# A change to a kernel

A Trainium2 kernel in Tile for eight cores. Each change is traced through the code before it is run; then its result is given, and at the end why.

## The inputs

From the reference program:

~~~python
kernel_name = 'mk_adaln_ffn_d1_seqx_r8_82b808'
~~~

The reference program's inputs, by name, type and shape, before any split over the cores:

~~~text
x: bfloat16 [128, 32, 256]
cond_2048: bfloat16 [128, 256]
L0_cond_W_emb: bfloat16 [256, 512]
L0_cond_b_emb: bfloat16 [512]
L0_cond_g_norm: bfloat16 [256]
L0_cond_W_qkv: bfloat16 [256, 768]
L0_cond_g_q: bfloat16 [16]
L0_cond_g_k: bfloat16 [16]
L0_cond_W_out: bfloat16 [256, 256]
L0_ffn_ln1_w: bfloat16 [256]
L0_ffn_ln2_w: bfloat16 [256]
L0_ffn_Wq: bfloat16 [256, 256]
L0_ffn_Wk: bfloat16 [256, 256]
L0_ffn_Wv: bfloat16 [256, 256]
L0_ffn_Wo: bfloat16 [256, 256]
L0_ffn_A: bfloat16 [256, 16]
L0_ffn_B: bfloat16 [16, 1024]
L0_ffn_W_in_base: bfloat16 [1024, 256]
L0_ffn_W_up_base: bfloat16 [1024, 256]
L0_ffn_W_down: bfloat16 [256, 1024]
~~~

## The kernel

This version passes the check below. Parts that the changes do not touch are left out, as marked.

~~~python
# ... lines 1 to 6 stand in the diff
ET = mybir.EngineType
BF = mybir.dt.bfloat16
F32 = mybir.dt.float32
NG = 2
LEAD = 4000
def input_shard_spec():
    return {
# ... lines 14 to 16 left out
class Bank:
    def __init__(self, cls, dt):
        self.cls, self.dt, self.slot, self.t, self.left = cls, dt, None, None, 0
class Op:
    def __init__(self, eng, dur, fn, deps, banks):
        self.eng, self.dur, self.fn, self.deps, self.banks = eng, dur, fn, deps, banks
        self.tail, self.start, self.end, self.users, self.alt = 0, None, None, [], []
# ... lines 24 to 30 stand in the diff
            wr, rd = self.last.setdefault(k, ([], []))
            if isinstance(k, Bank):
                deps += wr + rd
                banks.append(k)
            else:
                deps += wr
        for k in w:
            wr, rd = self.last.setdefault(k, ([], []))
            deps += wr + rd
            if isinstance(k, Bank) and k not in banks:
                banks.append(k)
        o = Op(eng, dur, fn, list(dict.fromkeys(deps)), banks)
        o.bonus = self.bonus
        for k in r:
            if k not in w:
                self.last[k][1].append(o)
        for k in w:
            if isinstance(k, Bank) or k in r:
                self.last[k] = ([o], [])
            else:
                self.last[k] = (self.last[k][0] + [o], [])
        for b in banks:
            b.left += 1
        self.ops.append(o)
        return o
    def schedule(self, free, slots):
        for o in self.ops:
            for d in o.deps:
                d.users.append(o)
        for o in reversed(self.ops):
            o.tail = o.dur + max((u.tail + (self.HOP[o.eng] if u.eng != o.eng else 0) for u in o.users), default=0)
        pool = {c: {s: 0 for s in ss} for c, ss in slots.items()}
        todo, order = list(self.ops), []
        while todo:
            ready = {}
            for o in todo:
                if any(d.end is None for d in o.deps):
                    continue
                base, ok = 0, True
                for b in o.banks:
                    if b.slot is None:
                        if not pool[b.cls]:
                            ok = False
                            break
                        base = max(base, min(pool[b.cls].values()))
                if not ok:
                    continue
# ... lines 78 to 83 stand in the diff
            picks = []
            for e, c in ready.items():
                lo = min(z[0] for z in c)
                picks.append(max((z for z in c if z[0] <= lo + self.slack), key=lambda z: (z[1].tail + z[1].bonus, -z[0])))
            t, o, o.eng, o.dur, o.fn = min(picks, key=lambda z: z[0])
            for b in o.banks:
                if b.slot is None:
                    b.slot = min(pool[b.cls], key=lambda s: pool[b.cls][s])
                    del pool[b.cls][b.slot]
            o.start, o.end = t, t + o.dur
            free[o.eng] = o.end
            for b in o.banks:
                b.left -= 1
                if b.left == 0:
                    pool[b.cls][b.slot] = o.end + self.HOP[o.eng]
# ... lines 99 to 105 stand in the diff
            for b in o.banks:
                if b.slot in busy:
                    lo, hi = span.get(b, (o.start, 0))
# ... lines 109 to 128 stand in the diff
    T = 512
    NT = 4 // NG
    GT = T // NG
    NB = 16 // NG
    with tc.sbuf_pool(name="cst", bufs=1) as cst, tc.psum_pool(name="ps", bufs=1) as ps, \
            tc.manual_schedule(engines={ET.Pool, ET.PE, ET.Activation, ET.DVE}):
        pl = Plan()
        def sb(shape, dt=BF, name=None):
# ... lines 137 to 144 stand in the diff
            return pl.op("DVE", dur, fn, r, w)
        def pool(dur, fn, r, w):
# ... lines 147 to 153 stand in the diff
        bembT = sb([128, 4], name="bembT")
        gnormT = sb([128, 2], name="gnormT")
        wqkv = sb([128, 2, 768], name="wqkv")
        gq = sb([128, 16], name="gq")
        gk = sb([128, 16], name="gk")
        wout = sb([128, 2, 256], name="wout")
# ... lines 160 to 166 stand in the diff
        wvT = sb([128, 2, 256], name="wvT")
        winT = sb([128, 2, 1024], name="winT")
        wupT = sb([128, 2, 1024], name="wupT")
        wdnT = sb([128, 8, 256], name="wdnT")
        def ck(ap):
# ... lines 172 to 178 stand in the diff
        strip = sb([128, 152], name="strip")
        nc.vector.memset(ones[:], 1.0)
        nc.vector.memset(epst[:], 1e-6)
        nc.vector.memset(zer[:], 0.0)
        nc.vector.memset(strip[:], 0.0)
# ... lines 184 to 194 stand in the diff
        nc.sync.dma_start(out=gk[:], in_=I["L0_cond_g_k"][:].unsqueeze(0).to_broadcast([128, 16]))
        nc.sync.dma_start(out=wout[:], in_=ck(I["L0_cond_W_out"][:, :]))
        with nc.allow_non_contiguous_dma("tiny"):
# ... lines 198 to 210 stand in the diff
        ident = sb([128, 128], name="ident")
# ... lines 212 to 217 stand in the diff
        ln1f = sb([128, 2], F32, name="ln1f")
# ... lines 219 to 225 stand in the diff
            nc.gpsimd.affine_select(out=hb[:], in_=ones[:, 0:8], pattern=[[-16, 8]], compare_op=ALU.is_ge,
                                    fill=0.0, base=0, channel_multiplier=1)
            nc.gpsimd.affine_select(out=strip[:, 24:32], in_=hb[:], pattern=[[16, 8]], compare_op=ALU.is_ge,
                                    fill=0.0, base=15, channel_multiplier=-1)
# ... lines 230 to 237 stand in the diff
            nc.vector.tensor_tensor(out=selT[:, 0:16, :], in0=selT[:, 0:16, :], in1=gqk[:].unsqueeze(1).to_broadcast([128, 16, 16]), op=ALU.mult)
        dve(430, k_gqk, ("gq", "selT"), ("selT",))
        def k_mask():
            for j in range(4):
                p = slice(32 * j, 32 * j + 32)
                nc.gpsimd.affine_select(out=maskC[p, :], in_=zer[p, :], pattern=[[-1, 32]], compare_op=ALU.is_ge,
                                        fill=-1e30, base=0, channel_multiplier=1)
        def k_vbd(g):
            nc.gpsimd.memset(vbd[g][:], 0.0)
# ... lines 247 to 253 stand in the diff
        pool(762, k_wout, ("wout", "ident"), ("wout",))
        def k_ln():
            nc.gpsimd.tensor_copy(out=ln1f[:], in_=ln1[:])
# ... lines 257 to 262 stand in the diff
                for o in range(2):
                    mm(bk.t[:, 128 * c:128 * c + 128], wo[:, o, 128 * c:128 * c + 128], a_sb[:, o, :], start=(c == 0 and o == 0), stop=(o == 1))
        woa_ops = lambda: (pe(260, k_woA, ("wo", "a"), (bk,)),
                           dve(331, lambda: nc.vector.tensor_copy(out=woA[:].rearrange("p c r -> p (c r)"), in_=bk.t[:, 0:256]), (bk,), ("woA",)))
        ssT = sb([128, 4, 16], F32, name="ssT")
        GT_ = sb([128, 2, 16], F32, name="GT_")
        shT = sb([128, 2, 16], name="shT")
        bT, bS = bank(dt=BF), bank()
        def f():
            for c in range(2):
                nc.tensor.transpose(bT.t[:, 16 * c:16 * c + 16], cond_sb[:, 128 * c:128 * c + 128], ident[0:16, 0:16])
        pe(130, f, ("cond", "ident"), (bT,))
        dve(81, lambda: nc.vector.tensor_copy(out=condT[:, :, 0:16], in_=bT.t[:, 0:32].rearrange("p (c b) -> p c b", c=2)), (bT,), ("condT",))
        def f():
            for k in range(4):
                for c in range(2):
                    mm(bS.t[:, 16 * k:16 * k + 16], wemb[:, c, 128 * k:128 * k + 128], condT[:, c, :], start=(k == 0 and c == 0), stop=(c == 1))
        pe(300, f, ("condT", "wemb"), (bS,))
        def f():
            nc.vector.tensor_tensor(out=ssT[:], in0=bS.t[:, 0:64].rearrange("p (k b) -> p k b", k=4), in1=bembT[:].unsqueeze(2).to_broadcast([128, 4, 16]), op=ALU.add)
            nc.vector.scalar_tensor_tensor(out=GT_[:], in0=ssT[:, 0:2, :], scalar=1.0, in1=gnormT[:].unsqueeze(2).to_broadcast([128, 2, 16]), op0=ALU.add, op1=ALU.mult)
            nc.vector.tensor_copy(out=shT[:], in_=ssT[:, 2:4, :])
        dve(330, f, (bS, "bemb"), ("GT", "shT"))
        mine = [sb([128, 256], name=f"mine{q}") for q in range(4)]
        every = [sb([128, 8, 256], name=f"every{q}") for q in range(4)]
        def rstd(nm, rows, cols, dst, src, n, r, w):
            lnv = sb([rows, cols], F32, name="ln" + nm)
            act(cols, lambda: nc.scalar.activation(out=lnv[:], in_=src(), func=AF.Ln, scale=1.0 / n, bias=epst[0:rows, :]), r + ("ones", "tab0"), (nm + "ln",), 120)
# ... lines 291 to 306 stand in the diff
            o = act(cols, lambda: nc.scalar.activation(out=dst(), in_=src(), func=AF.Copy, **kw), r, w)
            if scale is None:
                o.alt.append(("DVE", 60 + (0.53 if lowp else 1.06) * cols, lambda: nc.vector.tensor_copy(out=dst(), in_=src())))
            else:
                o.alt.append(("DVE", 60 + 1.06 * cols, lambda: nc.vector.tensor_scalar(out=dst(), in0=src(), scalar1=scale, scalar2=None, op0=ALU.mult)))
        XT = {}
        def s_xn(g):
            ssq = sb([128, NT], F32, name=f"ssx{g}")
            r = sb([128, NT], F32, name=f"rx{g}")
# ... lines 316 to 323 stand in the diff
                dve(163, lambda t=t: nc.vector.tensor_scalar(out=dg[:, t, :], in0=ident[:], scalar1=r[:, t:t + 1], scalar2=None, op0=ALU.mult),
                    (f"rx{g}", "ident"), (f"dgx{g}",))
            u = sb([128, 2, GT], name=f"ux{g}")
            xnT = sb([128, 2, GT], name=f"xnT{g}")
            bs = slice(g * NB, g * NB + NB)
            cs = 512 // GT
            for c0 in range(0, 2, cs):
                p = bank()
                def f(c0=c0, p=p):
                    for c in range(cs):
                        for t in range(NT):
                            o = GT * c + 128 * t
                            mm(p.t[:, o:o + 128], x_sb[:, g * NT + t, 128 * (c0 + c):128 * (c0 + c) + 128], dg[:, t, :], start=(c == 0 and t == 0), stop=True)
                pe(4 * 66, f, (xk, f"dgx{g}"), (p,))
# ... lines 338 to 341 left out
            add = lambda e: e.tensor_tensor(out=xnT[:].rearrange("p c (b s) -> p c b s", s=32), in0=u[:].rearrange("p c (b s) -> p c b s", s=32),
                                            in1=shT[:, :, bs].unsqueeze(3).to_broadcast([128, 2, NB, 32]), op=ALU.add)
            if g == 0:
                dve(602 * 2 // cs, lambda: add(nc.vector), (f"ux{g}", "shT"), (f"xnT{g}",))
            else:
                pool(1105 * 2 // cs, lambda: add(nc.gpsimd), (f"ux{g}", "shT"), (f"xnT{g}",))
            XT[g] = xnT
        def proj_V(g, xT, xk, w, wk, off, nm):
            v = sb([128, NB, 4, 16], name=f"v{nm}{g}")
            for u in range(0, NB, 8):
                p = bank()
                n = min(8, NB - u)
                def f(u=u, p=p, n=n):
                    for c in range(2):
                        for b in range(n):
                            for he in range(4):
# ... lines 358 to 364 stand in the diff
                pool(30 + 65 * NB, lambda row=row, he=he: nc.gpsimd.tensor_copy(out=vbd[g][row, :, :, he, 0:16], in_=v[row]),
# ... lines 366 to 375 stand in the diff
            kq = sb([128, 4, GT], name=f"kq{g}")
            sq = sb([128, 4, GT], name=f"sq{g}")
            st = 512 // GT
            for o, i in ((256, 0), (0, 2)):
                for j in range(0, 2, st):
                    a, b = i + j, i + j + min(st, 2)
                    p = pair_T(xT, (xk,), wqkv, "wqkv", o + 128 * j)
                    k2 = kq[:, a:b, :]
                    s2 = sq[:, a:b, :]
                    act(512, lambda s2=s2, p=p: nc.scalar.activation(out=s2.rearrange("p i t -> p (i t)"), in_=p.t[:], func=AF.Square), (p, "tab0"), (f"sq{g}",))
                    copyA(lambda k2=k2: k2.rearrange("p i t -> p (i t)"), lambda p=p: p.t[:], (p,), (f"kq{g}{a}",))
            pm = bank()
            def f():
                for i in range(4):
                    mm(pm.t[:, 0:GT], strip[:, 24 - 8 * i:152 - 8 * i], sq[:, i, :], start=(i == 0), stop=(i == 3))
# ... lines 391 to 394 left out
            kbd = sb([128, 2, NB, 4, 32], name=f"kbdA{g}")
            kn = sb([128, 2, GT], name=f"kn{g}")
            qT = sb([128, 2, GT], name=f"qTA{g}")
            for i in range(0, 4, st):
                p = bank()
                def f(p=p, i=i):
                    for j in range(st):
                        mm(p.t[:, GT * j:GT * j + GT], selT[:, 8 * (i + j):8 * (i + j) + 8, :].rearrange("p h d -> p (h d)"), r[:], start=(j == 0), stop=True)
                pe(512 * C, f, (f"rqk{g}", "selT"), (p,))
                dst = (kn, qT)[i // 2]
# ... lines 405 to 410 left out
        def s_qkvB(g):
            x1, xk = X1[g]
            kbd = sb([128, 2, NB, 4, 32], name=f"kbdB{g}")
            kn = sb([128, 2, GT], name=f"knB{g}")
            qT = sb([128, 2, GT], name=f"qTB{g}")
# ... lines 416 to 426 left out
        def s_attn(g, causal):
            nm = "B" if causal else "A"
            kbd, qT = KQ[nm, g]
            v = vbd[g]
            S = [bank("a") for rb in range(2)]
            def f():
                for t in range(NT):
                    for hf in range(2):
                        for q4 in range(4):
                            for rb in range(2):
                                b, row, off = 4 * t + q4, slice(64 * rb, 64 * rb + 64), 256 * t + 128 * hf
                                mm(S[rb].t[32 * q4:32 * q4 + 32, off:off + 128], qT[row, hf, 32 * b:32 * b + 32],
                                   kbd[row, hf, b, :, :].rearrange("p x k -> p (x k)"), start=(t == 0 and hf == 0), stop=False)
                if causal:
# ... lines 441 to 447 stand in the diff
            for rb in range(2):
                dve(60 + 1.06 * W, lambda rb=rb: nc.vector.tensor_reduce(out=ms[rb][:], in_=S[rb].t[:, 0:W].rearrange("p (x k) -> p x k", k=32), op=ALU.max, axis=AX.X),
                    (S[rb],), (f"m{nm}{g}{rb}",))
                pe(W * C, lambda rb=rb: mm(S[rb].t[:, 0:W], negid[:], ms[rb][:].unsqueeze(2).to_broadcast([128, 8 * NT, 32]), start=False, stop=True),
                   (f"m{nm}{g}{rb}", "negid"), (S[rb],))
                act(W, lambda rb=rb: nc.scalar.activation(out=P[rb][:].rearrange("p t h j -> p (t h j)"), in_=S[rb].t[:, 0:W], func=AF.Exp),
                    (S[rb], "tab0"), (f"p{nm}{g}{rb}",))
                p = bank(dt=BF)
                def f(rb=rb, p=p):
                    for t in range(NT):
                        for hf in range(2):
                            o = 256 * t + 128 * hf
                            nc.tensor.transpose(p.t[:, o:o + 128], P[rb][:, t, hf, :], ident[:])
                pe(2 * NT * 66, f, (f"p{nm}{g}{rb}", "ident"), (p,))
                dst = PT[:].rearrange("p t (h r) j -> p r t h j", r=2)[:, rb]
                src = lambda p=p: p.t[:, 0:W].rearrange("p (t h j) -> p t h j", t=NT, h=2)
                copyA(lambda dst=dst: dst, src, (p,), (f"pt{nm}{g}",), W, lowp=True)
            osb = sb([128, NT, 256], name=f"o{nm}{g}")
            for t in range(NT):
                p = bank()
                def f(t=t, p=p):
                    for q in range(4):
                        for q4 in range(4):
# ... lines 471 to 477 stand in the diff
                    nc.vector.reciprocal(rd[:], ov[:, :, 16])
                    nc.vector.tensor_tensor(out=osb[:, t, :].rearrange("p (x d) -> p x d", d=16), in0=ov[:, :, 0:16],
                                            in1=rd[:].unsqueeze(2).to_broadcast([128, 16, 16]), op=ALU.mult)
                dve(530, f, (p,), (f"o{nm}{g}",))
            p = bank(dt=BF)
            def f():
                for c in range(2):
                    for t in range(NT):
                        nc.tensor.transpose(p.t[:, GT * c + 128 * t:GT * c + 128 * t + 128],
                                            osb[:, t, 128 * c:128 * c + 128], ident[:])
            pe(2 * NT * 66, f, (f"o{nm}{g}", "ident"), (p,))
            oT = sb([128, 2, GT], name=f"oT{nm}{g}")
            copyA(lambda: oT[:].rearrange("p c t -> p (c t)"), lambda: p.t[:, 0:2 * GT], (p,), (f"oT{nm}{g}",), 2 * GT, lowp=True)
            OT[nm, g] = oT
        X1, X2, XY = {}, {}, {}
        def s_outA(g):
            oT = OT["A", g]
            y = sb([128, NT, 256], name=f"y{g}")
            ssq = sb([128, NT], F32, name=f"ssy{g}")
            for t in range(NT):
                p = bank()
                def f(t=t, p=p):
                    for c in range(2):
                        mm(p.t[:, 0:256], oT[:, c, 128 * t:128 * t + 128], wout[:, c, :], start=(c == 0), stop=(c == 1))
                pe(512 * C, f, (f"oTA{g}", "wout"), (p,))
                junk = sb([128, 256], name=f"jy{g}{t}")
# ... lines 504 to 514 left out
            x1, x2 = sb([128, 2, GT], name=f"x1{g}"), sb([128, 2, GT], name=f"x2{g}")
            for c in range(2):
                p = bank()
                def f(c=c, p=p):
                    for t in range(NT):
                        mm(p.t[:, 128 * t:128 * t + 128], y[:, t, 128 * c:128 * c + 128], dg[:, t, :], start=(t == 0), stop=True)
# ... lines 521 to 523 left out
                    ("DVE", 60 + 1.3 * GT, lambda: nc.vector.tensor_scalar(out=x1[:, c, :], in0=p.t[:, 0:GT], scalar1=ln1f[:, c:c + 1], scalar2=None, op0=ALU.mult)))
                o2 = lambda c=c, p=p: dve(60 + 1.3 * GT, lambda: nc.vector.tensor_scalar(out=x2[:, c, :], in0=p.t[:, 0:GT], scalar1=ln2f[:, c:c + 1], scalar2=None, op0=ALU.mult),
                                          (p, "lnf"), (f"x2{g}",)).alt.append(
                    ("ACT", 55 + 0.83 * GT + 94, lambda: nc.scalar.activation(out=x2[:, c, :], in_=p.t[:, 0:GT], func=AF.Copy, scale=ln2f[:, c:c + 1])))
                for q in ((o1, o2), (o2, o1))[c]:
                    q()
            X1[g], X2[g] = (x1, (f"x1{g}",)), (x2, (f"x2{g}",))
            xy = sb([128, NT, 256], name=f"xy{g}")
            pool(30 + 1.05 * 512 * NT, lambda: nc.gpsimd.tensor_tensor(out=xy[:], in0=x_sb[:, g * NT:g * NT + NT, :], in1=y[:], op=ALU.add), (f"y{g}", f"x{g * NT // 2}"), (f"xy{g}",))
            XY[g] = xy
        UP = {}
        n2 = 512 // GT
        def s_up(g):
            x2, xk = X2[g]
            up = sb([128, 8, GT], name=f"up{g}")
            for j in range(0, 8, n2):
                p = pair_T(x2, xk, wupT, "wup", 128 * j)
                copyA(lambda j=j: up[:, j:j + n2, :].rearrange("p i t -> p (i t)"), lambda p=p: p.t[:], (p,), (f"up{g}{j}",))
# ... lines 542 to 578 stand in the diff
        def each(f, *a):
            for g in R:
                pl.bonus = (NG - 1 - g) * LEAD
                f(g, *a)
            pl.bonus = 0
        each(s_xn)
        each(s_qkvA)
        each(s_attn, False)
        woa_ops()
        each(s_outA)
        each(s_qkvB)
        each(s_up)
# ... lines 591 to 612 stand in the diff
            if cc is None and o.start >= open_at:
                cm = tc.collective(replica_groups=[list(range(8))], shared_outs=[e[:] for e in every], sems=4)
                cc = cm.__enter__()
# ... lines 616 to 629 stand in the diff
~~~

## The check

Each version is built for the chip and then run in the instruction-level simulator with its race detector on. The run must end, and the outputs must be finite and agree with the reference within bounds. A version can fail by a data race, a semaphore race, a deadlock, NaN or inf, wrong values, a read of memory that it has not written, or a refusal by the build. The simulator fills memory that was never written with NaN and refuses most reads of bytes that still belong to an earlier tile. Tile gives a tile its slot at its first write; tiles of one tag take their slots in the order in which the code first writes them, while other ready work may be reordered; a deadlock over slots is found when the kernel is built.

## Change 1, to the kernel above

~~~diff
--- before.py
+++ after.py
@@ -1,6 +1,7 @@
 import heapq
 from concourse import mybir
-import concourse.bass as bass
+from concourse.libnrt import PhysicalAddress
+from concourse.replica_groups import get_dma_mask_from_physical, logical_to_physical_core_id
 AF = mybir.ActivationFunctionType
 ALU = mybir.AluOpType
 AX = mybir.AxisListType
@@ -24,7 +25,7 @@
 class Plan:
     HOP = {"PE": 200, "ACT": 150, "DVE": 150, "POOL": 200}
     def __init__(self):
-        self.ops, self.last, self.bonus, self.slack = [], {}, 0, 120
+        self.ops, self.last, self.bonus, self.slack, self.warm = [], {}, 0, 120, 13700
     def op(self, eng, dur, fn, r=(), w=()):
         deps, banks = [], []
         for k in r:
@@ -78,6 +79,8 @@
                 cand = []
                 for eng, dur, fn in [(o.eng, o.dur, o.fn)] + o.alt:
                     t = max([base, free.get(eng, 0)] + [d.end + (self.HOP[d.eng] if d.eng != eng else 0) for d in o.deps])
+                    if eng == "PE" and t < self.warm:
+                        dur *= 1.63
                     cand.append((t + dur, t, eng, dur, fn))
                 _, t, eng, dur, fn = min(cand, key=lambda z: z[0])
                 ready.setdefault(eng, []).append((t, o, eng, dur, fn))
@@ -99,7 +102,8 @@
             order.append(o)
             todo.remove(o)
         return order
-    def fill_pe(self, order, begin, slots, fn, share, cost):
+    def fill_pe(self, order, begin, slots, fn):
+        TICK, NEED = 3413.3, 3700
         busy = {s: [] for s in slots}
         span = {}
         for o in order:
@@ -109,20 +113,36 @@
                     span[b] = (lo, max(hi, o.end + self.HOP[o.eng]))
         for b, (lo, hi) in span.items():
             busy[b.slot].append((lo, hi))
-        t, new = begin, []
+        t, gaps, have = begin, [], {}
         for o in [o for o in order if o.eng == "PE"]:
-            gap = o.start - t
-            n = int((gap - 100) * share(t) / cost(t))
-            if n > 0:
-                for s in slots:
-                    if all(hi <= t or lo >= o.start for lo, hi in busy[s]):
+            while o.start - t > 150:
+                e = min(o.start, (int(t / TICK) + 1) * TICK)
+                free = [s for s in slots if all(hi <= t or lo >= e for lo, hi in busy[s])]
+                if free and e - t > 150:
+                    gaps.append((t, e, max(free, key=lambda s: min([lo for lo, hi in busy[s] if lo >= e], default=1e9)), e < o.start))
+                t = e
+            k = int((o.start + o.end) / 2 / TICK)
+            have[k] = have.get(k, 0) + o.cols
+            t = o.end
+        new, hold = [], {}
+        for k in sorted({int((a + e) / 2 / TICK) for a, e, s, z in gaps}):
+            mine = [g for g in gaps if int((g[0] + g[1]) / 2 / TICK) == k]
+            cold = self.warm > k * TICK + 100
+            rate = 0.85 if cold else 0.52
+            room = sum(e - a - (0 if z else 60) for a, e, s, z in mine) / rate
+            lack = NEED * (1.2 if cold else 1) - have.get(k, 0)
+            f = 1.0 if k < 6 else min(1.0, lack / room) if lack > 0 else 0
+            for a, e, s, z in mine:
+                n = int((e - a - (0 if z else 60)) / rate * f / 256 + (0.95 if cold else 0.2 if k < 5 else 0.5))
+                if n > 0:
+                    b, past = hold.get(s, (None, 0))
+                    if b is None or any(past <= lo < a for lo, hi in busy[s]):
                         b = Bank("b", F32)
                         b.slot = s
-                        d = Op("PE", 0, lambda b=b, n=n: fn(b, n), [], [b])
-                        d.start = d.end = t + 1
-                        new.append(d)
-                        break
-            t = o.end
+                    hold[s] = b, e
+                    d = Op("PE", 0, lambda b=b, n=n: fn(b, n), [], [b])
+                    d.start = d.end = a + 1
+                    new.append(d)
         return order + new
 def kernel(tc, ins, outs):
     nc = tc.nc
@@ -137,8 +157,11 @@
             return cst.tile(shape, dt, name=name)
         def bank(cls="b", dt=F32):
             return Bank(cls, dt)
-        def pe(dur, fn, r, w):
-            return pl.op("PE", dur + 40, fn, r, w)
+        C = 0.51
+        def pe(dur, fn, r, w, cols=None):
+            o = pl.op("PE", dur + 8, fn, r, w)
+            o.cols = dur / C if cols is None else cols
+            return o
         def act(cols, fn, r, w, extra=0):
             return pl.op("ACT", 55 + 0.83 * cols + extra, fn, r, w)
         def dve(dur, fn, r, w):
@@ -147,7 +170,6 @@
             return pl.op("POOL", dur, fn, r, w)
         def mm(*a, **k):
             nc.tensor.matmul(*a, skip_group_check=True, **k)
-        C = 0.51
         x_sb = sb([128, 4, 256], name="x_sb")
         cond_sb = sb([16, 256], name="cond_sb")
         wemb = sb([128, 2, 512], name="wemb")
@@ -160,7 +182,9 @@
         ln1 = sb([128, 2], name="ln1")
         ln2 = sb([128, 2], name="ln2")
         wo = sb([128, 2, 256], name="wo")
+        a16 = sb([128, 2, 16], name="a16")
         a_sb = sb([128, 2, 128], name="a_sb")
+        b4 = sb([128, 256], name="b4")
         b_sb = sb([128, 1024], name="b_sb")
         wqT = sb([128, 2, 256], name="wqT")
         wkT = sb([128, 2, 256], name="wkT")
@@ -172,7 +196,6 @@
             return ap.rearrange("(c p) f -> p c f", p=128)
         I = ins
         xv = I["x"][:, :, :].flatten_outer_dims().rearrange("(t p) d -> p t d", p=128)
-        nc.scalar.preload_act_table_set("natural_log_exp_and_others")
         ones = sb([128, 512], name="ones")
         epst = sb([128, 1], F32, name="epst")
         zer = sb([128, 32], name="zer")
@@ -184,11 +207,12 @@
         nc.vector.memset(a_sb[:], 0.0)
         nc.vector.memset(b_sb[:], 0.0)
         nc.scalar.dma_start(out=cond_sb[:], in_=I["cond_2048"][:, :])
+        nc.scalar.preload_act_table_set("natural_log_exp_and_others")
         nc.sync.dma_start(out=x_sb[:, 0:2, :], in_=xv[:, 0:2, :])
-        nc.scalar.dma_start(out=wemb[:], in_=ck(I["L0_cond_W_emb"][:, :]))
+        nc.sync.dma_start(out=wemb[:], in_=ck(I["L0_cond_W_emb"][:, :]))
         with nc.allow_non_contiguous_dma("tiny"):
-            nc.sync.dma_start(out=bembT[:], in_=I["L0_cond_b_emb"][:].rearrange("(c p) -> p c", p=128))
-            nc.sync.dma_start(out=gnormT[:], in_=I["L0_cond_g_norm"][:].rearrange("(c p) -> p c", p=128))
+            nc.scalar.dma_start(out=bembT[:], in_=I["L0_cond_b_emb"][:].rearrange("(c p) -> p c", p=128))
+            nc.scalar.dma_start(out=gnormT[:], in_=I["L0_cond_g_norm"][:].rearrange("(c p) -> p c", p=128))
         nc.sync.dma_start(out=x_sb[:, 2:4, :], in_=xv[:, 2:4, :])
         nc.sync.dma_start(out=wqkv[:], in_=ck(I["L0_cond_W_qkv"][:, :]))
         nc.sync.dma_start(out=gq[:], in_=I["L0_cond_g_q"][:].unsqueeze(0).to_broadcast([128, 16]))
@@ -198,13 +222,13 @@
             nc.sync.dma_start(out=ln1[:], in_=I["L0_ffn_ln1_w"][:].rearrange("(c p) -> p c", p=128))
             nc.sync.dma_start(out=ln2[:], in_=I["L0_ffn_ln2_w"][:].rearrange("(c p) -> p c", p=128))
         nc.sync.dma_start(out=wo[:], in_=ck(I["L0_ffn_Wo"][:, :]))
-        nc.sync.dma_start(out=a_sb[:, :, 0:16], in_=ck(I["L0_ffn_A"][:, :]))
+        nc.sync.dma_start(out=a16[:], in_=ck(I["L0_ffn_A"][:, :]))
         nc.sync.dma_start(out=b_sb[0:16, :], in_=I["L0_ffn_B"][:, :])
         for dst, nm in ((wkT, "Wk"), (wqT, "Wq"), (wvT, "Wv"), (winT, "W_in_base"), (wupT, "W_up_base"), (wdnT, "W_down")):
             nc.sync.dma_start(out=dst[:], in_=I["L0_ffn_" + nm][:, :], transpose=True)
-        for key, t in (("cond", 11500), ("wemb", 12200), ("x0", 11600), ("bemb", 12600), ("x1", 13100), ("wqkv", 14200), ("gq", 14300),
-                       ("wout", 14800), ("ln", 16000), ("wo", 16400), ("a", 16600), ("b", 16900), ("wk", 18100), ("wq", 19300), ("wv", 20500),
-                       ("win", 22800), ("wup", 24900), ("wdn", 27000)):
+        for key, t in (("cond", 11000), ("x0", 11080), ("wemb", 12050), ("bemb", 12500), ("x1", 12400), ("wqkv", 13700), ("gq", 13800),
+                       ("wout", 14000), ("ln", 15000), ("wo", 15400), ("a16", 15600), ("b", 15900), ("wk", 17100), ("wq", 18300), ("wv", 19500),
+                       ("win", 21800), ("wup", 23900), ("wdn", 26000)):
             pl.op("IN:" + key, t, None, (), (key,))
             Plan.HOP["IN:" + key] = 0
         condT = sb([128, 2, 16], name="condT")
@@ -212,6 +236,7 @@
         negid = sb([128, 128], name="negid")
         hb = sb([128, 8], name="hb")
         msk = sb([128, 4], F32, name="msk")
+        msk16 = sb([128, 4], name="msk16")
         selT = sb([128, 32, 16], name="selT")
         gqk = sb([128, 16], F32, name="gqk")
         maskC = sb([128, 32], name="maskC")
@@ -219,7 +244,8 @@
         ln2f = sb([128, 2], F32, name="ln2f")
         woA = sb([128, 2, 128], name="woA")
         vbd = [sb([128, NB, 4, 4, 17], name=f"vbd{g}") for g in range(NG)]
-        pl.op("DVE", 0, None, (), ("ones",))
+        pl.op("IN:ones", 9500, None, (), ("ones",))
+        Plan.HOP["IN:ones"] = 0
         pool(240, lambda: nc.gpsimd.affine_select(out=ident[:], in_=ones[:, 0:128], pattern=[[-1, 128]], compare_op=ALU.is_equal,
                                                   fill=0.0, base=0, channel_multiplier=1), ("ones",), ("ident",))
         def k_strip():
@@ -230,8 +256,10 @@
         pool(400, k_strip, ("ones",), ("strip",))
         pool(775, lambda: nc.gpsimd.affine_select(out=selT[:], in_=ones[:].rearrange("p (c d) -> p c d", d=16), pattern=[[-1, 32], [0, 16]],
                                                   compare_op=ALU.is_equal, fill=0.0, base=0, channel_multiplier=1), ("ones",), ("selT",))
-        dve(77, lambda: nc.vector.tensor_reduce(out=msk[:], in_=strip[:, 24:32].rearrange("p (g e) -> p e g", e=4), op=ALU.add, axis=AX.X),
-            ("strip",), ("msk",))
+        def k_msk():
+            nc.vector.tensor_reduce(out=msk[:], in_=strip[:, 24:32].rearrange("p (g e) -> p e g", e=4), op=ALU.add, axis=AX.X)
+            nc.vector.tensor_copy(out=msk16[:], in_=msk[:])
+        dve(150, k_msk, ("strip",), ("msk",))
         dve(102, lambda: nc.vector.tensor_scalar(out=negid[:], in0=ident[:], scalar1=-1.0, scalar2=None, op0=ALU.mult), ("ident",), ("negid",))
         def k_gqk():
             nc.vector.scalar_tensor_tensor(out=gqk[:], in0=gq[:], scalar=0.25, in1=gk[:], op0=ALU.mult, op1=ALU.mult)
@@ -247,7 +275,7 @@
             for he in range(4):
                 nc.gpsimd.memset(vbd[g][32 * he:32 * he + 32, :, :, he, 16:17], 1.0)
         for g in range(NG):
-            pool(2400 * 2 // NG, lambda g=g: k_vbd(g), (), (f"vbd{g}",))
+            pool(2400 * 2 // NG, lambda g=g: k_vbd(g), ("ident", "strip", "selT"), (f"vbd{g}",))
         def k_wout():
             for c in range(2):
                 nc.gpsimd.tensor_tensor(out=wout[:, c, 128 * c:128 * c + 128], in0=wout[:, c, 128 * c:128 * c + 128], in1=ident[:], op=ALU.add)
@@ -257,6 +285,14 @@
             nc.gpsimd.tensor_copy(out=ln2f[:], in_=ln2[:])
         pool(250, k_ln, ("ln",), ("lnf",))
         pool(632, k_mask, ("ones",), ("maskC",))
+        def k_a():
+            nc.gpsimd.tensor_copy(out=a_sb[:].rearrange("p c (i r) -> p c i r", r=32)[:, :, :, 0:16], in_=a16[:].unsqueeze(2).to_broadcast([128, 2, 4, 16]))
+        pool(250, k_a, ("a16",), ("a",))
+        def k_b4():
+            nc.gpsimd.memset(b4[:], 0.0)
+            for i in range(4):
+                nc.gpsimd.tensor_copy(out=b4[32 * i:32 * i + 16, :], in_=b_sb[0:16, 256 * i:256 * i + 256])
+        pool(1500, k_b4, ("b",), ("b4",))
         bk = bank()
         def k_woA(bk=bk):
             for c in range(2):
@@ -291,16 +327,17 @@
             act(cols, lambda: nc.scalar.activation(out=dst[:], in_=lnv[:], func=AF.Exp, scale=-0.5), (nm + "ln", "tab0"), w, 50)
         def pair_T(xT, xk, w, wk, o, extra=None, er=()):
             n = 512 // GT
+            more = extra is not None
             p = bank()
             def f():
                 for i in range(n):
                     for c in range(2):
                         mm(p.t[:, GT * i:GT * i + GT], w[:, c, o + 128 * i:o + 128 * i + 128], xT[:, c, :], start=(i == 0 and c == 0),
-                           stop=(c == 1 and extra is None))
-                if extra is not None:
+                           stop=(c == 1 and not more))
+                if callable(extra):
                     for i in range(n):
                         extra(p, i)
-            pe(2 * 512 * C + (150 if extra is None else 150 + 512 * C), f, xk + (wk,) + tuple(er), (p,))
+            pe(2 * 512 * C + (512 * C if callable(extra) else 0), f, xk + (wk,) + tuple(er), (p,))
             return p
         def copyA(dst, src, r, w, cols=512, scale=None, lowp=False):
             kw = {} if scale is None else {"scale": scale}
@@ -316,8 +353,11 @@
             xk = f"x{g * NT // 2}"
             for t in range(NT):
                 junk = sb([128, 256], name=f"jx{g}{t}")
-                act(256, lambda t=t, junk=junk: nc.scalar.activation(out=junk[:], in_=x_sb[:, g * NT + t, :], func=AF.Square, accum_out=ssq[:, t:t + 1]),
-                    (xk, "tab0"), (f"ssx{g}",), 130)
+                o = act(256, lambda t=t, junk=junk: nc.scalar.activation(out=junk[:], in_=x_sb[:, g * NT + t, :], func=AF.Square, accum_out=ssq[:, t:t + 1]),
+                        (xk, "tab0"), (f"ssx{g}",), 130)
+                o.alt.append(("DVE", 345, lambda t=t, junk=junk: nc.vector.tensor_tensor_reduce(
+                    out=junk[:], in0=x_sb[:, g * NT + t, :], in1=x_sb[:, g * NT + t, :], scale=1.0, scalar=0.0, op0=ALU.mult, op1=ALU.add,
+                    accum_out=ssq[:, t:t + 1])))
             rstd(f"rx{g}", 128, NT, r, lambda: ssq[:], 256, (f"ssx{g}",), (f"rx{g}",))
             dg = sb([128, NT, 128], name=f"dgx{g}")
             for t in range(NT):
@@ -358,7 +398,7 @@
                                 rhs = w[:, c, off:off + 256].rearrange("p (q x d) -> p q x d", x=4, d=16)[:, :, he, :]
                                 mm(p.t[32 * he:32 * he + 32, 64 * b:64 * b + 64], xT[:, c, 32 * (u + b):32 * (u + b) + 32], rhs,
                                    start=(c == 0 and b == 0), stop=(c == 1))
-                pe(8 * n * 10, f, (xk, wk), (p,))
+                pe(8 * n * 10, f, (xk, wk), (p,), 8 * n * 16)
                 copyA(lambda u=u, n=n: v[:, u:u + n].rearrange("p b g d -> p (b g d)"), lambda p=p, n=n: p.t[:, 0:64 * n], (p,), (f"v{nm}{g}",), 64 * n)
             for he in range(4):
                 row = slice(32 * he, 32 * he + 32)
@@ -366,10 +406,16 @@
                      (f"v{nm}{g}",), (f"vbd{g}",))
         def mk_kbd(g, nm, kbd, kn, kk):
             for e in range(4):
-                dve(58 + 0.4 * 2 * GT, lambda e=e: nc.vector.tensor_scalar(out=kbd[:, :, :, e, :].rearrange("p c b k -> p (c b) k"),
+                o = dve(58 + 0.4 * 2 * GT, lambda e=e: nc.vector.tensor_scalar(out=kbd[:, :, :, e, :].rearrange("p c b k -> p (c b) k"),
                                                                           in0=kn[:].rearrange("p c (b k) -> p (c b) k", k=32),
                                                                           scalar1=msk[:, e:e + 1], scalar2=None, op0=ALU.mult),
                     (kk, "msk"), (f"kbd{nm}{g}",))
+                o.alt.append(("ACT", 200 + 0.83 * 2 * GT, lambda e=e: nc.scalar.activation(
+                    out=kbd[:, :, :, e, :].rearrange("p c b k -> p (c b) k"), in_=kn[:].rearrange("p c (b k) -> p (c b) k", k=32),
+                    func=AF.Copy, scale=msk[:, e:e + 1])))
+                o.alt.append(("POOL", 1105, lambda e=e: nc.gpsimd.tensor_tensor(
+                    out=kbd[:, :, :, e, :].rearrange("p c b k -> p (c b) k"), in0=kn[:].rearrange("p c (b k) -> p (c b) k", k=32),
+                    in1=msk16[:, e:e + 1].unsqueeze(2).to_broadcast([128, 2 * NB, 32]), op=ALU.mult)))
         KQ = {}
         def s_qkvA(g):
             xT, xk = XT[g], f"xnT{g}"
@@ -441,7 +487,7 @@
                     for rb in range(2):
                         mm(S[rb].t[:, 0:W], ident[:], maskC[:].unsqueeze(1).to_broadcast([128, W // 32, 32]), start=False, stop=False)
             W = 256 * NT
-            pe(16 * NT * 12 + (2 * W * C if causal else 0), f, (f"kbd{nm}{g}", f"qT{nm}{g}", "maskC", "ident"), S)
+            pe(16 * NT * 11 + (2 * W * C if causal else 0), f, (f"kbd{nm}{g}", f"qT{nm}{g}", "maskC", "ident"), S, 16 * NT * 32 + (2 * W if causal else 0))
             ms = [sb([128, 8 * NT], name=f"m{nm}{g}{rb}") for rb in range(2)]
             P = [sb([128, NT, 2, 128], name=f"p{nm}{g}{rb}") for rb in range(2)]
             PT = sb([128, NT, 4, 128], name=f"pt{nm}{g}")
@@ -471,7 +517,7 @@
                             b = 4 * t + q4
                             mm(p.t[32 * q4:32 * q4 + 32, 68 * q:68 * q + 68], PT[:, t, q, 32 * q4:32 * q4 + 32],
                                v[:, b, q, :, :].rearrange("p h d -> p (h d)"), start=(q == 0), stop=True)
-                pe(16 * 14, f, (f"pt{nm}{g}", f"vbd{g}"), (p,))
+                pe(16 * 15, f, (f"pt{nm}{g}", f"vbd{g}"), (p, f"pv{nm}{g}"), 16 * 17)
                 rd = sb([128, 16], F32, name=f"rd{nm}{g}{t}")
                 def f(t=t, p=p, rd=rd):
                     ov = p.t[:, 0:272].rearrange("p (x d) -> p x d", d=17)
@@ -542,37 +588,51 @@
             UP[g] = up
         def s_ffn(g):
             oT, (x2, xk), up = OT["B", g], X2[g], UP[g]
-            pu, pz = bank(), bank()
+            last = g == NG - 1
+            pz = bank("a")
             def f():
                 for c in range(2):
                     mm(pz.t[:, 0:GT], woA[:, c, :], oT[:, c, :], start=(c == 0), stop=(c == 1))
                 for c in range(2):
-                    mm(pu.t[:, 0:GT], a_sb[:, c, :], x2[:, c, :], start=(c == 0), stop=(c == 1))
-            pe(4 * GT * C, f, ("a", "woA", f"oTB{g}") + xk, (pu, pz))
+                    mm(pz.t[:, GT:2 * GT], a_sb[:, c, :], x2[:, c, :], start=False, stop=(c == 1))
+            pe(4 * GT * C, f, ("a", "woA", f"oTB{g}") + xk, (pz,))
             th = sb([128, GT], name=f"th{g}")
             mu = sb([128, GT], name=f"mu{g}")
             act(GT, lambda: nc.scalar.activation(out=th[:], in_=pz.t[:, 0:GT], func=AF.Tanh), (pz, "tab1"), (f"th{g}",))
-            dve(60 + 1.06 * GT, lambda: nc.vector.scalar_tensor_tensor(out=mu[:], in0=pu.t[:, 0:GT], scalar=0.1, in1=th[:], op0=ALU.mult, op1=ALU.mult),
-                (pu, f"th{g}"), (f"mu{g}",))
+            dve(60 + 1.06 * GT, lambda: nc.vector.scalar_tensor_tensor(out=mu[:], in0=pz.t[:, GT:2 * GT], scalar=0.1, in1=th[:], op0=ALU.mult, op1=ALU.mult),
+                (pz, f"th{g}"), (f"mu{g}",))
             ac = sb([128, 8, GT], name=f"act{g}")
+            banks = []
             for j in range(0, 8, n2):
+                if last:
+                    banks.append(pair_T(x2, xk, winT, "win", 128 * j, True, (f"pvB{g}",)))
+                    continue
                 def extra(p, i, j=j):
                     mm(p.t[:, GT * i:GT * i + GT], b_sb[:, 128 * (j + i):128 * (j + i) + 128], mu[:], start=False, stop=True)
-                p = pair_T(x2, xk, winT, "win", 128 * j, extra, ("b", f"mu{g}"))
+                banks.append(pair_T(x2, xk, winT, "win", 128 * j, extra, ("b", f"mu{g}")))
+            if last:
+                def f():
+                    for i in range(n2):
+                        for k, p in enumerate(banks):
+                            mm(p.t[:, GT * i:GT * i + GT], b4[32 * k:32 * k + 32, 128 * i:128 * i + 128], mu[32 * k:32 * k + 32, :], start=False, stop=True)
+                pe(2 * GT * C + 200, f, ("b4", f"mu{g}"), tuple(banks), 512)
+            for j, p in zip(range(0, 8, n2), banks):
                 sg = sb([128, 512], name=f"sg{g}{j}")
                 act(512, lambda p=p, sg=sg: nc.scalar.activation(out=sg[:], in_=p.t[:], func=AF.Silu), (p, "tab1"), (f"sg{g}{j}",))
                 dve(335, lambda j=j, sg=sg: nc.vector.tensor_tensor(out=ac[:, j:j + n2, :].rearrange("p i t -> p (i t)"), in0=sg[:],
                                                                   in1=up[:, j:j + n2, :].rearrange("p i t -> p (i t)"), op=ALU.mult),
-                    (f"sg{g}{j}", f"up{g}{j}"), (f"act{g}",))
+                    (f"sg{g}{j}", f"up{g}{j}"), (f"act{g}{j}",))
+            pd = [bank("a") for t in range(NT)]
+            for j in range(0, 8, n2):
+                for t in range(NT):
+                    def f(t=t, j=j):
+                        for k in range(j, j + n2):
+                            mm(pd[t].t[:, 0:256], ac[:, k, 128 * t:128 * t + 128], wdnT[:, k, :], start=(k == 0), stop=(k == 7))
+                    pe(n2 * 256 * C, f, (f"act{g}{j}", "wdn"), (pd[t],))
             for t in range(NT):
-                p = bank()
-                def f(t=t, p=p):
-                    for k in range(8):
-                        mm(p.t[:, 0:256], ac[:, k, 128 * t:128 * t + 128], wdnT[:, k, :], start=(k == 0), stop=(k == 7))
-                pe(8 * 256 * C, f, (f"act{g}", "wdn"), (p,))
                 q = g * NT + t
-                dve(331, lambda t=t, p=p, q=q: nc.vector.tensor_tensor(out=mine[q][:], in0=p.t[:, 0:256], in1=XY[g][:, t, :], op=ALU.add),
-                    (p, f"xy{g}"), (f"mine{q}",))
+                dve(331, lambda t=t, q=q: nc.vector.tensor_tensor(out=mine[q][:], in0=pd[t].t[:, 0:256], in1=XY[g][:, t, :], op=ALU.add),
+                    (pd[t], f"xy{g}"), (f"mine{q}",))
                 pl.op("POOL", 100, ("send", q), (f"mine{q}", "sendq"), ("sendq",))
         R = range(NG)
         pl.op("ACT", 0, None, (), ("tab0",))
@@ -591,22 +651,16 @@
         each(s_attn, True)
         pl.op("ACT", 1283, lambda: nc.scalar.preload_act_table_set("silu_and_others"), (), ("tab0", "tab1"))
         each(s_ffn)
-        order = pl.schedule({"PE": 9500, "ACT": 11700, "DVE": 10900, "POOL": 9400},
+        order = pl.schedule({"PE": 9600, "ACT": 11000, "DVE": 10250, "POOL": 9600},
                             {"a": ["a0", "a1", "a2"], "b": ["b0", "b1", "b2", "b3", "b4"]})
         def dummy(b, n):
             for _ in range(n):
-                mm(b.t[:], ones[:, 0:128], ones[:], start=True, stop=True)
-        order = pl.fill_pe(order, 9500, ["b0", "b1", "b2", "b3", "b4"], dummy, lambda t: 1.1 if t < 13500 else 0.9 if t < 17000 else 0.6, lambda t: 430 if t < 13500 else 263)
+                mm(b.t[:, 0:256], ones[:, 0:128], ones[:, 0:256], start=True, stop=True)
+        order = pl.fill_pe(order, 9600, ["a0", "a1", "a2", "b0", "b1", "b2", "b3", "b4"], dummy)
         order.sort(key=lambda o: o.start)
         open_at = 45000
         cc = cm = None
-        incs = {}
         ov = outs[0][:, :, :].flatten_outer_dims().rearrange("(r t p) d -> p r t d", r=8, p=128)
-        def store(q):
-            cc.wait_inc(cc.sems[q], incs[q], acquire=[every[q][:]])
-            for h in range(2):
-                (nc.sync, nc.scalar)[h].dma_start(out=ov[:, 4 * h:4 * h + 4, q, :], in_=every[q][:, 4 * h:4 * h + 4, :])
-        done = []
         for o in order:
             if o.fn is None:
                 continue
@@ -616,14 +670,20 @@
             for b in o.banks:
                 if b.t is None:
                     b.t = ps.tile([128, 512 if b.dt == F32 else 1024], b.dt, tag=b.slot, name=b.slot)
-            if isinstance(o.fn, tuple):
-                g = o.fn[1]
-                done.append(g)
-                if len(done) > 2:
-                    store(done.pop(0))
-                incs[g] = cc.remote_dma_broadcast_einops(every[g][:], mine[g][:], remote_sem=cc.sems[g], repeat="R p f -> S p R f")
-            else:
+            if not isinstance(o.fn, tuple):
                 o.fn()
-        for q in done:
-            store(q)
+        sender = lambda phys, dst: get_dma_mask_from_physical(phys, dst)
+        for arm in tc.SwitchCoreId([ET.Pool], n=128):
+            rank = arm.logical % 8
+            phys = [logical_to_physical_core_id(arm.logical - rank + r, arm.node_id_4) for r in range(8)]
+            root = PhysicalAddress.from_phys(phys[0], node_id=arm.node_id_4)
+            for q in range(4):
+                cc.remote_dma(every[q][:, rank, :], mine[q][:], remote_sem=cc.sems[q], pid=root.pnc, routing_id=root.rid,
+                              dma_engine_mask=sender(phys[rank], phys[0]))
+            if rank == 0:
+                for q in range(4):
+                    cc.wait_inc(cc.sems[q], sum(sender(p, phys[0]).bit_count() for p in phys), acquire=[every[q][:]])
+        for q in range(4):
+            for h in range(2):
+                (nc.sync, nc.scalar)[h if q == 3 else 0].dma_start(out=ov[:, 4 * h:4 * h + 4, q, :], in_=every[q][:, 4 * h:4 * h + 4, :])
         cm.__exit__(None, None, None)
~~~

### Trace

1. The diff, hunk by hunk.
- Imports: `PhysicalAddress` and two core-id helpers come in, `bass` goes out.
- `Plan`: a `warm` time of 13700 stretches early PE durations.
- `fill_pe`: rewritten; dummies may also use slots `a0`..`a2`.
- `pe`: gains `cols`; `C` moves up.
- New tiles `a16`, `b4`, `msk16`; the A load goes to `a16`; some DMAs change queue.
- New ops `k_a`, `k_b4`; `k_msk` also writes `msk16`.
- `pair_T`: `extra` may be `True`. New alternates appear for the square sum and `kbd`.
- `s_ffn`: one `pz` bank for two products, a deferred B product in the last group, two `pd` banks, keys `act{g}{j}`.
- The tail: the broadcast becomes a send to rank 0, and all stores move to the end.

2. Names. `C` is now defined before `def pe`, so `dur / C` resolves. `o.cols` is set on every op made by `pe`, and the printed PE ops all come from it. `fill_pe` reads `cols` only from the scheduled `order`, not from its own dummies. No printed remaining line uses `bass.`.

3. Can a dummy overwrite a live bank? A gap (t, e) takes slot s only under `all(hi <= t or lo >= e ...)`. The dummy starts at a+1, with e − a above 150. A real bank that ended by a has its last op earlier in the sort; one starting at lo ≥ e comes later. A held dummy bank spans several gaps only if no real lo falls in `past <= lo < a`; otherwise a fresh `Bank` is made. For a0 with gaps (10000, 10240) and (10400, 10700) and a real bank from 10250 to 10390, the second gap takes a new tile. The `any(past <= lo < a ...)` test closes this. The output of 256 fp32 columns is 1 KiB and fits a bank.

4. `a_sb`. The DVE memset clears it. `k_a` writes columns 32i..32i+15 for i = 0..3 from `a16`, under key "a", and both `k_woA` and the `s_ffn` product depend on "a". The operand shapes [128,2,4,16] match. The products on partitions 32i..32i+15 are four copies of the 16 rows, and the other partitions are zero. `woA` inherits that form, so `th` and `mu` do as well.

5. Group 0, `extra`: `b_sb[:, ...]` has rows 16..127 zero, so only the first copy in `mu` counts. The value is the same as with a single copy.

6. Group 1: `banks` holds four entries for j = 0, 2, 4, 6 (GT = 256, n2 = 2). Entry k, half i needs B columns 128·(2k+i) = 256k + 128i. `b4[32*i:32*i+16] = b_sb[0:16, 256i:256i+256]`, so `b4[32k:32k+32, 128i:...]` is exactly that. First trip: k=0, i=0, columns 0..127. Middle: k=2, i=0, columns 512..639. Last: k=3, i=1, columns 896..1023. Rows 16..31 of each block are zeroed by the memset.

7. Do row tiles collide in PSUM? The Trainium skill's PSUM page reports an error when different row tiles write one bank × quadrant together. Here row tile k always writes bank k, in both halves. The preceding `pair_T` matmul uses all 128 rows, so it occupies every row group. The starts 0, 32, 64 and 96 are the legal positions. Pool writes into SBUF only. The memset and copies of `b4` overlap, and Tile orders them.

8. Accumulation. In `pz`, the matmul at columns 0..255 with `start=True` clears the bits of the bank; columns 256..511 then begin with `start=False` and overwrite, and c=1 adds. This is the skill's idiom of one clear per bank with disjoint columns. In `pair_T` with `True`, i=0, c=0 clears, half 1 overwrites then adds, and step 6 adds the last term. In `pd[t]`, k=0 clears and k=1..7 add, with separate banks for t=0 and t=1.

9. Can the banks run out? Class "b" has five slots: group 1 holds four until `mu1`, leaving one for `oTB1` and for group 0. `pair_T` waits on `pvB1`, so attention has released most of its needs. Class "a" has three: `S` for B1 takes two and `pz0` one. The tanh of `pz0` waits on `tab1`, whose load depends on every `tab0` reader, hence on the Exp of B1; so `pd0` comes after both `S` banks of B1 can be released. Then `pz1` and two `pd0` banks make three. `pd1` waits for slots that `pz1` gives back after `mu1` and `pd0` through its adds. No cycle appears.

10. One weakness in `schedule`: a two-bank op is admitted if one slot of the class is free, and the second `min(pool...)` would then raise. Step 9 keeps `pz0` plus `S` within three. Whether `S` of the two groups ever meet depends on retimed durations that cannot be summed from the printed lines. It stays a possibility only.

11. Alternates. The Pool `kbd` form reads `kn` and `msk16`, both SBUF. The ACT form takes an fp32 [128,1] scale. Both write the bytes of the DVE form under the same key, and `msk16` is written inside the op keyed "msk". `tensor_tensor_reduce` accumulates into fp32 `ssq`. None touches PSUM from Pool.

12. `open_at = 45000` is unchanged. If every op started earlier, `cc` would remain `None`. wdn arrives at 26000 and two attention rounds and the FFN have to fit; the printed code does not give the final time, so this stays open but minor.

13. The sends. Rank r sends `mine[q]` into `every[q][:, r, :]` on rank 0, so eight disjoint 256-column blocks cover it. Rank 0 waits per q on `sems[q]` for the sum of the senders' mask bit counts, one full count for all eight sends, itself included. Each q has its own semaphore, so no increment of q+1 can meet q's wait. `mine[q]` is a local read that Tile orders after the DVE add.

14. Stores on rank 0: `acquire=[every[q][:]]` stands before `dma_start(... in_=every[q]...)`, so the data is there on rank 0.

15. Stores on ranks 1..7: the `if rank == 0` wait is skipped and nothing sends to them, yet the same stores read their `every`. Those bytes are never written on those cores, so their output copies would be NaN. Does that count? The answer depends on which core's copy is compared. The sender explicitly targets `phys[0]`, and the output is a full tensor on each core rather than a shard. The printed text does not state which copies are compared. Nothing on rank 0 reads those bytes, so its result is unaffected.

16. Weighing. The arithmetic of the FFN rewrite closes in steps 4 to 8, the dummies in step 3, the bank count mostly in step 9. The riskiest access is the store of `every` on ranks 1..7. If those copies are compared, NaN comes first; if rank 0 holds the result, the line `acquire=[every[q][:]]` closes it. The design, a gather to a root, fits the latter. The forecast is a narrow pass, with NaN on the non-root cores the main rival.

Verdict before the run: it passes the check (chance of passing: 60 in 100).

### Result

The version read memory that it had not written, or went out of bounds.

~~~text
concourse.bass_interp.WorkerFailure: Worker process crashed during simulation: 4 (exit code 1), 7 (exit code 1), 8 (exit code 1)
Worker 4 raised RuntimeError: Attempt to read data for sbuf tensor every0_177 (id: 53) accessed memory that's uninitialized
(The other workers' errors are in this exception's `raised`, and on stderr.)
~~~

## Trying a fix

Step 15 found it. The message's uninitialized `every0_177` is likely the tile named `every0`, which ranks 1 to 7 store although only `phys[0]` is sent data. The stores have to run on rank 0 alone, and its Pool arm is the place that already declares their counts.

~~~diff
--- before.py
+++ after.py
@@ -684,6 +684,5 @@
                 for q in range(4):
                     cc.wait_inc(cc.sems[q], sum(sender(p, phys[0]).bit_count() for p in phys), acquire=[every[q][:]])
-        for q in range(4):
-            for h in range(2):
-                (nc.sync, nc.scalar)[h if q == 3 else 0].dma_start(out=ov[:, 4 * h:4 * h + 4, q, :], in_=every[q][:, 4 * h:4 * h + 4, :])
+                    for h in range(2):
+                        nc.gpsimd.dma_start(out=ov[:, 4 * h:4 * h + 4, q, :], in_=every[q][:, 4 * h:4 * h + 4, :])
         cm.__exit__(None, None, None)
~~~

No core but rank 0 reads `every` now, and there each store waits for its own arm's count. All four sends precede the first store on Pool, so that wait holds back none of this core's sends. The new risk is larger: ranks 1 to 7 leave their outputs unwritten, and if the check compares those copies it reports NaN. A plain DMA inside a Pool arm may also be refused. The gather's design suggests rank 0 holds the result, which makes this near even. Chance of passing: 54 in 100.

The patched version passed the check.

The pass confirms that the check needs no read of `every` and no store on ranks 1 to 7, and that a Pool arm takes the stores; the patched version was not run on a chip. The patch cures the fault. It gives up the stores on `nc.sync` and `nc.scalar`, and ranks 1 to 7 write no output. "The stores have to run on rank 0 alone" is too strict: sending to every core was another way, and so was a local write of `every` on each core.

## Why change 1 failed

The rule is in the check: a `dma_start` read of SBUF bytes that nothing has written fails by itself, whichever output is compared. As called here, `cc.wait_inc` executes nothing by itself, and the join pads the other arms' count without writing a byte, so the loop after the arms found its count met on the other seven cores and no data behind it.

Before the change, `remote_dma_broadcast_einops(every[g][:], ...)` filled the buffer on every core, and `store` declared the count with `acquire=` first.

By the code, the root's data would be unharmed on a chip, where the failing version's other cores would copy stale bytes to their outputs.

The trace in hindsight. Step 15 went wrong. It found the lines and wrote "Those bytes are never written on those cores", then asked "Does that count?" and made it hang on which core's output is compared. The check's own text, "a read of memory that it has not written", fails the version at the read, before any comparison, so the case was certain on seven cores. Its "NaN" was also the wrong kind, and step 16 repeated it as the main rival. Step 16 also wrote that, if rank 0 holds the result, `acquire=[every[q][:]]` closes the risky store; that is false, since the line brings no write to the other seven cores, whose stores read `every` all the same. The patched version passes with no store on those cores, so their outputs were not what failed.

Step 14 leans on `acquire=[every[q][:]]` standing before the store. It omits that this declaration sits in one arm: the store after the join waits on the root for that count, while on other cores the join pads it.

Steps 10 and 12 left an empty slot pool and `cc` staying `None` open. The run reached a read of an `every` tile, so neither stopped the build here. The patched version keeps both code patterns and was built as well.

To carry over. When a broadcast to all cores becomes a gather to one root, check on each non-root core that every buffer read after the per-core arms has a local or remote write. A `dma_start` read of unwritten SBUF bytes fails this check whether or not that core's output is compared.
